# A change to a kernel

A Trainium2 kernel in raw Bass. Each change is traced through the code before it is run; then its result is given, and at the end why.

## The inputs

From the reference program:

~~~python
kernel_name = 'mk_gps_d2_gnn_r32_a1f4c3'
~~~

The reference program's inputs, by name, type and shape:

~~~text
x: float32 [3125, 256]
src: int32 [53125]
dst: int32 [53125]
L0_gnn_eps_down: float32 []
L0_gnn_W1_down: float32 [256, 64]
L0_gnn_lng_down: float32 [64]
L0_gnn_lnb_down: float32 [64]
L0_gnn_W2_down: float32 [64, 256]
L0_gnn_eps_up: float32 []
L0_gnn_W1_up: float32 [256, 64]
L0_gnn_lng_up: float32 [64]
L0_gnn_lnb_up: float32 [64]
L0_gnn_W2_up: float32 [64, 256]
L0_gnn_ln1_g: float32 [256]
L0_gnn_ln1_b: float32 [256]
L0_gnn_ln2_g: float32 [256]
L0_gnn_ln2_b: float32 [256]
L0_gnn_dir_emb: float32 [2, 256]
L0_mix_Wqkv: float32 [768, 256]
L0_mix_ln1_g: float32 [256]
L0_mix_ln1_b: float32 [256]
L0_mix_W1: float32 [256, 256]
L0_mix_b1: float32 [256]
L0_mix_W2: float32 [256, 256]
L0_mix_b2: float32 [256]
L0_mix_ln2_g: float32 [256]
L0_mix_ln2_b: float32 [256]
L0_ffn_gamma: float32 [256]
L0_ffn_beta: float32 [256]
L0_ffn_Wr: float32 [256, 8]
L0_ffn_br: float32 [8]
L0_ffn_W1: float32 [8, 256, 512]
L0_ffn_b1: float32 [8, 512]
L0_ffn_W2: float32 [8, 512, 256]
L0_ffn_b2: float32 [8, 256]
L1_gnn_W1: float32 [256, 256]
L1_gnn_b1: float32 [256]
L1_gnn_W2: float32 [256, 256]
L1_gnn_att_src: float32 [256]
L1_gnn_att_dst: float32 [256]
L1_gnn_b2: float32 [256]
L1_mix_Wq: float32 [256, 256]
L1_mix_Wkv: float32 [512, 256]
L1_mix_Wproj: float32 [256, 256]
L1_mix_bproj: float32 [256]
L1_ffn_gate_w: float32 [256, 16]
L1_ffn_gate_b: float32 [16]
L1_ffn_w1: float32 [16, 256, 512]
L1_ffn_w2: float32 [16, 256, 512]
L1_ffn_w3: float32 [16, 512, 256]
~~~

## The kernel

This version passes the check below. Parts that the changes do not touch are left out, as marked.

~~~python
from contextlib import ExitStack
import concourse.bass as bass
from concourse import mybir
F32 = mybir.dt.float32
BF16 = mybir.dt.bfloat16
F16 = mybir.dt.float16
I32 = mybir.dt.int32
ALU = mybir.AluOpType
ACT = mybir.ActivationFunctionType
AX = mybir.AxisListType
NODES = 3125
EDGES = 53125
C = 256
KC = C // 128
ROWS = 125
TILES = NODES // ROWS
GROUP = 5
GROUPS = TILES // GROUP
GROWS = GROUP * ROWS
# ... lines 20 to 24 left out
WINS = NODES // WIN
WPT = ROWS // WIN
CH = 128
CHUNKS = -(-EDGES // CH)
# ... lines 29 to 31 left out
CHUNK_ROWS = 512
DMA_ROWS = 112
START = 1
# ... lines 35 to 37 left out
def rows_dma(eng, out, in_, sem):
    eng.dma_start(out[0:DMA_ROWS], in_[0:DMA_ROWS]).then_inc(sem, 16)
    eng.dma_start(out[DMA_ROWS:ROWS], in_[DMA_ROWS:ROWS]).then_inc(sem, 16)
class Memory:
    def __init__(self, nc, stack, stage):
        self.nc, self.stack, self.stage = nc, stack, stage
# ... lines 44 to 46 left out
    def sb(self, name, shape, dt=F32):
        return self.stack.enter_context(self.nc.sbuf_tensor(f"{self.stage}_{name}", list(shape), dt))
    def ps(self, name, shape=(128, 512), dt=F32):
        return self.stack.enter_context(self.nc.psum_tensor(f"{self.stage}_{name}", list(shape), dt))
    def sem(self, name, start=START):
        self.sems.append(self.nc.alloc_semaphore(f"{self.stage}_{name}"))
        self.starts.append(start)
        return self.sems[-1]
    def block(self):
        for sem, start in zip(self.sems, self.starts):
# ... lines 57 to 62 left out
def carry(eng, m):
    eng.nop().then_inc(m.tick, 1)
# ... lines 65 to 79 left out
        last = nc.vector.scalar_tensor_tensor(out(u), out(u), rstd[:, u:u + 1], shift, ALU.mult, ALU.add)
# ... lines 81 to 99 left out
        last = nc.scalar.activation(dst[:, k, 4 * ROWS:GROWS], banks[2][:, k * ROWS:(k + 1) * ROWS], fn, **more)
# ... lines 101 to 110 left out
def two_by_two(eng, count, body):
    with eng.Fori(0, count // 2) as i:
        body(i * 2, 0, i)
        body(i * 2 + 1, 1, i)
    body(count - 1, 0, count // 2)
def overlapped(eng, count, early, late):
    for step in early:
# ... lines 118 to 154 left out
        xt = [m.sb(f"xt{i}", (128, KC, GROWS)) for i in range(2)]
# ... lines 156 to 159 left out
        ps_t = [m.ps(f"ps_t{i}") for i in range(3)]
# ... lines 161 to 166 left out
        t_done, xt_ready, y_done, y_used, kv_done, kv_read, kv_exp, key_ready, key_used = (
            m.sem(n) for n in ("t_done", "xt_ready", "y_done", "y_used", "kv_done", "kv_read", "kv_exp",
                               "key_ready", "key_used"))
# ... lines 170 to 307 left out
        w1, w2 = m.sb("w1", (128, KC, C)), m.sb("w2", (128, KC, C))
        b1 = m.sb("b1", (128, KC))
# ... lines 310 to 317 left out
        ps_t = [m.ps(f"ps_t{i}") for i in range(3)]
        ps_a = [m.ps(f"ps_a{i}") for i in range(2)]
        ps_o = [m.ps(f"ps_o{i}") for i in range(2)]
        w_in, qt_ready, a_done, a_used = (m.sem(n) for n in ("w_in", "qt_ready", "a_done", "a_used"))
        var_ready, std_ready = ([m.sem(n + str(i)) for i in range(2)] for n in ("var_ready", "std_ready"))
        x1_ready, t_done, x1t_ready, h_done, ht_ready, o_done, o_used = (
            m.sem(n) for n in ("x1_ready", "t_done", "x1t_ready", "h_done", "ht_ready", "o_done", "o_used"))
# ... lines 325 to 432 left out
def build_adjacency(nc, K, D):
    with ExitStack() as st:
# ... lines 435 to 454 left out
        ends = m.sb("ends", (1, 2, WINS))
        row = m.sb("row", (1, 2, WINS))
        table = m.sb("table", (1, WINS + 1), I32)
# ... lines 458 to 467 left out
        ps_t = [m.ps(f"ps_t{i}", (128, 1024), BF16) for i in range(4)]
        x_in, e_in, made, span_ready, spread, table_ready = (
# ... lines 470 to 507 left out
        def _(dve):
# ... lines 509 to 561 left out
            def tile(t, b, i):
                for w in range(WPT):
                    win, half = t * WPT + w, (b * WPT + w) % 2
                    first = dve.value_load(table[:, bass.ds(win, 1)], min_val=0, max_val=CHUNKS)
# ... lines 566 to 585 left out
            def tile(t, b, i):
                for w in range(WPT):
                    win = t * WPT + w
                    act.wait_ge(win_done, win + 3 + START)
                    if w == 0:
                        act.wait_ge(tile_used, t + 1 + START)
                    for bank, (a, z) in enumerate(((0, 20), (20, 25))):
                        last = nc.scalar.activation(
                            adj[b][:, a:z, w * WIN:(w + 1) * WIN],
                            ps_w[w % 2][bank][0:ROWS, 0:(z - a) * WIN].rearrange("p (s d) -> p s d", d=WIN),
                            ACT.Copy)
                    last.then_inc(win_read, 1)
                act.wait_ge(t_done, t + 1 + START)
                for n in range(4):
                    z = min((n + 1) * 8, TILES) - n * 8
                    last = nc.scalar.activation(
                        adj_t[b][:, n * 8 * ROWS:(n * 8 + z) * ROWS].rearrange("p (u s) -> p u s", s=ROWS),
                        ps_t[n][0:ROWS, 0:z * 128].rearrange("p (u s) -> p u s", s=128)[:, :, 0:ROWS], ACT.Copy)
                last.then_inc(t_read, 1)
# ... lines 605 to 638 left out
def load_tiles(sp, buffers, source, arrived, used):
    def load(t, c):
        rows_dma(sp, buffers[c], source[bass.ds(t, 1)].rearrange("t p n -> (t p) n"), arrived[c])
# ... lines 642 to 660 left out
        ps = [m.ps(f"ps{i}") for i in range(2)]
# ... lines 662 to 669 left out
            def tile(t, c, j):
                b = c % 2
                pe.wait_ge(arrived[c], (j + 1) * 32 + START)
                pe.wait_ge(used, (t if c == 0 else t - 1) + START)
                for s in range(TILES):
                    last = nc.tensor.matmul(ps[b][0:ROWS, 0:193], adj[c][:, s * ROWS:(s + 1) * ROWS],
                                            K.Yp[:, s, 0:193], start=(s == 0), stop=(s == TILES - 1))
                last.then_inc(done, 1)
# ... lines 678 to 680 left out
            def tile(t, b, i):
                dve.wait_ge(done, t + 1 + START)
                nc.vector.tensor_reduce(K.AGG[:, t, :], ps[b][0:ROWS, 0:192].rearrange("p (i f) -> p f i", i=3),
                                        AX.X, ALU.add)
                nc.vector.tensor_copy(K.DEG[:, bass.ds(t, 1)], ps[b][0:ROWS, 192:193]).then_inc(used, 1)
            two_by_two(dve, TILES, tile)
def gin_up(nc, K):
    cuts = [(a, min(a + 500, NODES)) for a in range(0, NODES, 500)]
    with ExitStack() as st:
# ... lines 690 to 692 left out
        ps = [m.ps(f"ps{i}") for i in range(7)]
        arrived = [m.sem(f"in{i}") for i in range(4)]
        used, summed, moved, turned = m.sem("used"), m.sem("summed"), m.sem("moved"), m.sem("turned")
# ... lines 696 to 703 left out
            def tile(t, b, i):
                pe.wait_ge(arrived[b], (i + 1) * 32 + START)
                for half in range(2):
                    for n, (a, z) in enumerate(cuts):
                        last = nc.tensor.matmul(ps[n][:, 0:z - a], K.Yp[:, t, half * 128:half * 128 + 128],
                                                adj_t[b][:, a:z], start=False, stop=False)
                last.then_inc(used, 1)
# ... lines 711 to 732 left out
def gin_tail(nc, K, stage, D, way, base, out):
    first = way == "down"
    with ExitStack() as st:
        m = Memory(nc, st, stage)
        w2 = m.sb("w2", (64, C))
# ... lines 738 to 740 left out
        wide = m.sb("wide", (ROWS, 2, C))
# ... lines 742 to 745 left out
        hid = m.sb("hid", (ROWS, GROUP, 64))
        hid_t = m.sb("hid_t", (64, GROWS))
        row = m.sb("row", (ROWS, GROUP, C))
        xt = m.sb("xt", (128, KC, GROWS))
        rest = m.sb("rest", (ROWS, GROUP, 64))
        ps_t = [m.ps(f"ps_t{i}") for i in range(3)]
        ps_h = [m.ps(f"ps_h{i}") for i in range(2)]
        ps_o = [m.ps(f"ps_o{i}") for i in range(2)]
        ps_y = m.ps("ps_y")
        w_in, hid_ready, h_done, hid_moved, o_done, o_used = (
            m.sem(n) for n in ("w_in", "hid_ready", "h_done", "hid_moved", "o_done", "o_used"))
        var_ready, std_ready = ([m.sem(n + str(i)) for i in range(2)] for n in ("var_ready", "std_ready"))
        row_ready, t_done, xt_ready, y_done, y_used = (
# ... lines 759 to 761 left out
        loads = 8 if first else 7
# ... lines 763 to 765 left out
            def tile(g, b, i):
                tiles = bass.ds(g * GROUP, GROUP)
                pool.wait_ge(o_used, (g if b == 0 else g - 1) * 3 + START)
                nc.gpsimd.tensor_tensor(base_d[b][:], base[:, tiles, :],
                                        direction[:].unsqueeze(1).broadcast_to([ROWS, GROUP, C]),
                                        ALU.add).then_inc(base_ready, 1)
                if first:
                    pool.wait_ge(row_ready, g + 1 + START)
                    nc.gpsimd.tensor_copy(out[:, tiles, :], row[:]).then_inc(row_saved, 1)
# ... lines 775 to 790 left out
        def _(dve):
# ... lines 792 to 801 left out
            def hidden(g, b):
# ... lines 803 to 809 left out
            def group(g, b, then):
# ... lines 811 to 818 left out
                for k, (lo, hi) in enumerate(PAIRS):
                    dve.wait_ge(o_done, g * 3 + k + 1 + START)
# ... lines 821 to 842 left out
        def _(act):
            def hidden(g, b):
                act.wait_ge(var_ready[0], g + 1 + START)
                nc.scalar.activation(std[:], var_eps[:], ACT.Sqrt).then_inc(std_ready[0], 1)
                act.wait_ge(h_done, g + 1 + START)
                nc.scalar.activation(hid_t[:, 0:500], ps_h[0][0:64, 0:500], ACT.Copy)
                nc.scalar.activation(hid_t[:, 500:625], ps_h[1][0:64, 0:125], ACT.Copy).then_inc(hid_moved, 1)
            def group(g, b, then):
# ... lines 851 to 854 left out
                if first:
                    act.wait_ge(t_done, g + 1 + START)
                    copy_transposed(nc, xt, ps_t).then_inc(xt_ready, 1)
# ... lines 858 to 860 left out
        def _(pe):
            def hidden(g, b):
                pe.wait_ge(hid_ready, g + 1 + START)
# ... lines 864 to 868 left out
                last.then_inc(h_done, 1)
            def group(g, b, then):
                pe.wait_ge(hid_moved, g + 1 + START)
                for k, (lo, hi) in enumerate(PAIRS):
# ... lines 873 to 876 left out
                    last.then_inc(o_done, 1)
                if not first:
                    then(0)
                else:
                    pe.wait_ge(row_ready, g + 1 + START)
                    pe.wait_ge(xt_ready, g + START)
                    transpose_group(nc, K, row, ps_t).then_inc(t_done, 1)
                    pe.wait_ge(xt_ready, g + 1 + START)
# ... lines 885 to 891 left out
            pe.wait_ge(w_in, loads * 16 + START)
            overlapped(pe, GROUPS, (hidden,), group)
class Experts:
# ... lines 895 to 903 stand in the diff
    with ExitStack() as st:
        m = Memory(nc, st, f"route{X.layer}")
        wr = m.sb("wr", (128, KC, E))
        bias = m.sb("bias", (ROWS, E))
        wide = m.sb("wide", (ROWS, 2, C))
        stats, mv = m.sb("stats", (ROWS, GROUP, 6)), m.sb("mv", (ROWS, GROUP, 2))
        var_eps, std, rstd = (m.sb(n, (ROWS, GROUP)) for n in ("var_eps", "std", "rstd"))
        row = [m.sb(f"row{i}", (ROWS, GROUP, C)) for i in range(2)]
        xt = m.sb("xt", (128, KC, GROWS))
# ... lines 913 to 919 left out
        keep = m.sb("keep", (ROWS, E, TILES))
        total = m.sb("total", (ROWS, E, TILES))
        run = m.sb("run", (ROWS, E, TILES))
        base = m.sb("base", (ROWS, 4, E))
        base_i = m.sb("base_i", (ROWS, E), I32)
        place = m.sb("place", (ROWS, TILES, E))
        picked = m.sb("picked", (ROWS, TILES, 2, E))
        slot_f = m.sb("slot_f", (ROWS, TILES, 2))
# ... lines 928 to 934 stand in the diff
        spare = m.sb("spare", (128, 1))
        place_f = m.sb("place_f", (128, 4, X.slot_tiles))
        low_hot = m.sb("low_hot", (ROWS, GROUP * 2, 128))
        high_hot = m.sb("high_hot", (ROWS, GROUP * 2, X.slot_tiles))
        ps_t = [m.ps(f"ps_t{i}") for i in range(3)]
        ps_l, ps_p, ps_s, ps_r = m.ps("ps_l"), m.ps("ps_p"), m.ps("ps_s"), m.ps("ps_r")
# ... lines 941 to 948 stand in the diff
        @block.sync
        def _(sp):
            sp.dma_start(wr[:], D[names[0]].rearrange("(k p) o -> p k o", p=128)).then_inc(w_in, 16)
            sp.dma_start(bias[:], D[names[1]].partition_broadcast(ROWS)).then_inc(w_in, 16)
# ... lines 953 to 966 stand in the diff
            pool.wait_ge(filled, 1 + START)
            nc.gpsimd.affine_select(out=below[:], in_=below[:], compare_op=ALU.is_gt, fill=0.0,
                                    base=0, pattern=[[1, ROWS]], channel_multiplier=-1)
            nc.gpsimd.iota(tile_no[:], [[128, X.slot_tiles]], base=0, channel_multiplier=0,
                           allow_small_or_imprecise_dtypes=True)
            nc.gpsimd.iota(spare[:], [[1, 1]], base=2 * NODES + 1, channel_multiplier=1,
                           allow_small_or_imprecise_dtypes=True)
            nc.gpsimd.iota(node[:], [[ROWS, TILES], [NODES, 2]], base=1, channel_multiplier=1,
                           allow_small_or_imprecise_dtypes=True).then_inc(made, 1)
        @block.vector
        def _(dve):
# ... lines 978 to 987 left out
            dve.wait_ge(w_in, loads * 16 + START)
            dve.wait_ge(made, 1 + START)
            def prepare(g, b):
                r = row[b]
                if not isinstance(g, int):
                    dve.wait_ge(t_done, (g - 1) + START)
                    dve.wait_ge(saved, (g - 1) * 32 + START)
# ... lines 995 to 1001 left out
            def choose(g, b, then):
# ... lines 1003 to 1005 left out
                v.tensor_tensor(logit[:], ps_l[0:ROWS, 0:GROUP * E].rearrange("p (u e) -> p u e", e=E),
                                bias[:].unsqueeze(1).broadcast_to([ROWS, GROUP, E]), ALU.add).then_inc(l_used, 1)
# ... lines 1008 to 1030 left out
            v.tensor_tensor(both[:], pick[:, :, 0, :], pick[:, :, 1, :], ALU.add).then_inc(picks_ready, 1)
# ... lines 1032 to 1034 left out
            dve.wait_ge(counted, 1 + START)
# ... lines 1036 to 1053 left out
            v.tensor_tensor(place[:], ps_p[0:ROWS, 0:TILES * E].rearrange("p (t e) -> p t e", e=E),
                            total[:].rearrange("p e t -> p t e"), ALU.add)
            v.tensor_tensor(passed[:], tile_no[0:1].unsqueeze(2).broadcast_to([1, X.slot_tiles, E]),
                            base[0:1, 2, :].unsqueeze(1).broadcast_to([1, X.slot_tiles, E]), ALU.is_ge)
            dve.drain()
            v.tensor_tensor(place[:], place[:], base[:, 3, :].unsqueeze(1).broadcast_to([ROWS, TILES, E]), ALU.add)
# ... lines 1060 to 1072 stand in the diff
            v.tensor_reduce(slot_f[:], picked[:], AX.X, ALU.add)
            dve.drain()
            v.tensor_copy(K.slot[:], slot_f[:].rearrange("p t n -> p (t n)"))
            dve.drain()
# ... lines 1077 to 1082 left out
            with dve.Fori(0, GROUPS) as g:
                dve.wait_ge(hot_used, g + START)
                for u in range(GROUP):
                    for n in range(2):
# ... lines 1087 to 1089 left out
                        v.tensor_scalar(high_hot[:, u * 2 + n, :], K.number_row[0:ROWS, 0:X.slot_tiles],
                                        part[:, 0, at], node_n[:, at],
                                        ALU.is_equal, ALU.mult).then_inc(hot_ready, 1)
            dve.wait_ge(rows_found, 1 + START)
# ... lines 1094 to 1104 left out
        def _(act):
# ... lines 1106 to 1108 left out
            def group(g, b, then):
# ... lines 1110 to 1112 left out
                copy_transposed(nc, xt, ps_t).then_inc(xt_ready, 1)
# ... lines 1114 to 1118 left out
        def _(pe):
            pe.wait_ge(w_in, loads * 16 + START)
            def group(g, b, i):
                pe.wait_ge(row_ready, g + 1 + START)
                pe.wait_ge(xt_ready, g + START)
                transpose_group(nc, K, row[b], ps_t).then_inc(t_done, 1)
                pe.wait_ge(xt_ready, g + 1 + START)
# ... lines 1126 to 1132 left out
            pe.wait_ge(picks_ready, 1 + START)
            flat = both[:].rearrange("p t e -> p (t e)")
            nc.tensor.matmul(ps_p[0:ROWS, 0:TILES * E], below[:], flat, start=True, stop=True)
            nc.tensor.matmul(ps_s[0:ROWS, 0:TILES * E], K.ones[0:ROWS, 0:ROWS], flat, start=True, stop=True).then_inc(counted, 1)
            zero_bank(nc, K, ps_r, X.slot_tiles, start=True)
            with pe.Fori(0, GROUPS) as g:
                for n in range(GROUP * 2):
                    pe.wait_ge(hot_ready, g * (GROUP * 2) + n + 1 + START)
                    last = nc.tensor.matmul(ps_r[:, 0:X.slot_tiles], low_hot[:, n, :], high_hot[:, n, :],
# ... lines 1142 to 1343 stand in the diff
        got = [m.sb(f"got{i}", (ROWS, 2, GROUP, C)) for i in range(3)]
        loaded = [m.sem(f"loaded{i}") for i in range(3)]
        added, stored = m.sem("added"), m.sem("stored")
        block = m.block()
# ... lines 1348 to 1370 left out
        def _(act):
            if result is not None:
# ... lines 1373 to 1376 left out
                act.wait_ge(stored, GROUPS * 32 + START)
# ... lines 1378 to 1392 left out
def mix_tail_l1(nc, K, D):
    with ExitStack() as st:
        m = Memory(nc, st, "mix1")
        w = m.sb("w", (128, KC, C))
        bias = m.sb("bias", (ROWS, C))
# ... lines 1398 to 1401 left out
        ps_t = [m.ps(f"ps_t{i}") for i in range(3)]
        ps_a = [m.ps(f"ps_a{i}") for i in range(2)]
        ps_o = [m.ps(f"ps_o{i}") for i in range(2)]
        w_in, qt_ready, a_done, a_used, att_ready, t_done, att_t_ready, o_done, o_used = (
# ... lines 1406 to 1409 left out
        def _(sp):
            sp.dma_start(w[:], D["L1_mix_Wproj"].rearrange("(k p) o -> p k o", p=128)).then_inc(w_in, 16)
            sp.dma_start(bias[:], D["L1_mix_bproj"].partition_broadcast(ROWS)).then_inc(w_in, 16)
# ... lines 1413 to 1488 left out
def gcn(nc, K, D):
    with ExitStack() as st:
        m = Memory(nc, st, "gcn")
        adj = [m.sb(f"adj{i}", (ROWS, TILES * ROWS), BF16) for i in range(4)]
        bias = m.sb("bias", (ROWS, C))
# ... lines 1494 to 1505 left out
            def tile(t, c, j):
                b = c % 2
                pe.wait_ge(arrived[c], (j + 1) * 32 + START)
                pe.wait_ge(used, (t if c == 0 else t - 1) + START)
                for s in range(TILES):
                    w = adj[c][:, s * ROWS:(s + 1) * ROWS]
                    nc.tensor.matmul(ps_a[b][0:ROWS, :], w, K.Yp[:, s, 0:512], start=(s == 0), stop=(s == TILES - 1))
                    last = nc.tensor.matmul(ps_b[b][0:ROWS, 0:C], w, K.Yp[:, s, 512:768],
                                            start=(s == 0), stop=(s == TILES - 1))
                last.then_inc(done, 1)
# ... lines 1516 to 1519 left out
            def tile(t, b, i):
                dve.wait_ge(done, t + 1 + START)
                nc.vector.tensor_tensor(acc[:], ps_a[b][0:ROWS, 0:C], K.Y[:, t, :], ALU.add)
                dve.drain()
                nc.vector.tensor_tensor(acc[:], acc[:], ps_a[b][0:ROWS, C:2 * C], ALU.add)
                dve.drain()
                nc.vector.tensor_tensor(acc[:], acc[:], ps_b[b][0:ROWS, 0:C], ALU.add).then_inc(used, 1)
                dve.drain()
                nc.vector.scalar_tensor_tensor(acc[:], acc[:], K.DINV[:, bass.ds(t, 1)], bias[:], ALU.mult, ALU.add)
                dve.drain()
                nc.vector.tensor_scalar(K.XN[:, t, :], acc[:], 0.0, None, ALU.max)
                dve.drain()
            two_by_two(dve, TILES, tile)
def gat_project(nc, K, D):
    with ExitStack() as st:
# ... lines 1535 to 1537 left out
        row = [m.sb(f"row{i}", (ROWS, GROUP, C)) for i in range(2)]
        xt = m.sb("xt", (128, KC, GROWS))
# ... lines 1540 to 1542 left out
        ps_t = [m.ps(f"ps_t{i}") for i in range(3)]
        ps_y = [m.ps(f"ps_y{i}") for i in range(2)]
        w_in, row_ready, t_done, xt_ready, y_done, y_used, src_ready, turned, line_ready, line_out, spread = (
# ... lines 1546 to 1593 left out
        def _(pe):
            pe.wait_ge(w_in, 48 + START)
            def group(g, b):
                rows = row[b]
                if isinstance(g, int):
                    rows = K.XN
# ... lines 1600 to 1615 left out
def gat(nc, K, D):
    quads = [(a, min(a + 4, TILES)) for a in range(0, TILES, 4)]
    NQ = len(quads)
    with ExitStack() as st:
# ... lines 1620 to 1625 left out
        bias = m.sb("bias", (ROWS, C))
        small = m.sb("small", (ROWS, 2, 8))
        acc = m.sb("acc", (ROWS, C))
        ps_t = [m.ps(f"ps_t{i}") for i in range(4)]
        ps_o = [m.ps(f"ps_o{i}") for i in range(2)]
        arrived = [m.sem(f"in{i}") for i in range(4)]
        b_in, scored, first_exp, exped, weighed, t_done, t_read, o_done, o_used = (
# ... lines 1633 to 1643 left out
        def _(dve):
# ... lines 1645 to 1679 left out
            def step(j, r):
# ... lines 1681 to 1734 left out
        def _(act):
            def exponentials(t, b):
# ... lines 1737 to 1739 left out
                nc.scalar.activation(prob[b][:], score[b][:], ACT.Exp, bias=cell(b, shift1)).then_inc(first_exp, 1)
# ... lines 1741 to 1743 left out
            def move(t):
                for n, (a, z) in enumerate(quads):
                    act.wait_ge(t_done, t * NQ + n + 1 + START)
                    nc.scalar.activation(prob_t[:, a * ROWS:z * ROWS], ps_t[n % 4][0:ROWS, 0:(z - a) * ROWS],
                                         ACT.Copy).then_inc(t_read, 1)
# ... lines 1749 to 1760 left out
        def _(pe):
            def tile(t, b, i):
                pe.wait_ge(weighed, t + 1 + START)
                for n, (a, z) in enumerate(quads):
                    pe.wait_ge(t_read, t * NQ + max(n - 3, 0) + START)
                    for s in range(a, z):
                        last = nc.tensor.transpose(ps_t[n % 4][0:ROWS, (s - a) * ROWS:(s - a + 1) * ROWS],
                                                   prob[b][:, s * ROWS:(s + 1) * ROWS], K.ident_f[0:ROWS, 0:ROWS])
                    last.then_inc(t_done, 1)
                pe.wait_ge(o_used, (t if b == 0 else t - 1) + START)
                for n, (a, z) in enumerate(quads):
                    pe.wait_ge(t_read, t * NQ + n + 1 + START)
                    for s in range(a, z):
                        last = nc.tensor.matmul(ps_o[b][0:ROWS, 0:C], prob_t[:, s * ROWS:(s + 1) * ROWS],
                                                K.Y[:, s, :], start=(s == 0), stop=(s == TILES - 1))
                last.then_inc(o_done, 1)
# ... lines 1777 to 1779 left out
def program(nc, D, result):
    X0, X1 = Experts(0), Experts(1)
    slots = 128 * max(X0.slot_tiles, X1.slot_tiles)
    K = Kept()
    K.adj = nc.dram_tensor("adjacency", (TILES, ROWS, TILES * ROWS), BF16).ap()
    K.adj_t = nc.dram_tensor("adjacency_t", (TILES, ROWS, NODES), BF16).ap()
    K.rows_dram = nc.dram_tensor("expert_rows", (TILES, ROWS, C), F32).ap()
    K.pair = nc.dram_tensor("pair", (2 * NODES + 128, C), F32).ap()
    K.src_line = nc.dram_tensor("src_line", (TILES, ROWS), F32).ap()
    with ExitStack() as all_:
        def sb(stack, name, shape, dt=F32):
            return stack.enter_context(nc.sbuf_tensor(name, list(shape), dt))
        K.X = sb(all_, "X", (ROWS, TILES, C))
        K.ident_f, K.ident_b = sb(all_, "ident_f", (128, 128)), sb(all_, "ident_b", (128, 128), BF16)
        K.number_row, K.number_f = sb(all_, "number_row", (128, 128), F16), sb(all_, "number_f", (128, 128))
        K.zeros, K.ones = sb(all_, "zeros", (1, 512)), sb(all_, "ones", (128, 128))
# ... lines 1796 to 1802 stand in the diff
        with ExitStack() as layer:
            K.XN, K.X1 = sb(layer, "XN0", (ROWS, TILES, C)), sb(layer, "X1", (ROWS, TILES, C))
            K.QT = sb(layer, "QT0", (128, KC, NODES))
            K.Y, K.AGG = sb(layer, "Y0", (ROWS, TILES, 64)), sb(layer, "AGG", (ROWS, TILES, 64))
            K.Yp = sb(layer, "Yp0", (ROWS, TILES, 256), BF16)
            front(nc, K, "front0", D["L0_gnn_W1_down"], 64, D["L0_mix_Wkv"], D["L0_mix_Wq"], None)
            mix_tail_l0(nc, K, D)
            gin_down(nc, K)
# ... lines 1811 to 1818 stand in the diff
            with ExitStack() as early:
                K.QT = sb(early, "QT1", (128, KC, NODES))
                K.Yp = sb(early, "Yp1", (ROWS, TILES, 3 * C), BF16)
                degree_scale(nc, K)
                front(nc, K, "front1", D["L1_gnn_W1"], C, D["L1_mix_Wkv"], D["L1_mix_Wq"], K.DINV)
                mix_tail_l1(nc, K, D)
                gcn(nc, K, D)
# ... lines 1826 to 1833 stand in the diff
    a = {k: np.ascontiguousarray(v) for k, v in inputs.items()}
    wqkv = a.pop("L0_mix_Wqkv")
    a["L0_mix_Wq"] = np.ascontiguousarray(wqkv[:C].T)
    a["L0_mix_Wkv"] = np.ascontiguousarray(wqkv[C:].T)
# ... lines 1838 to 1848 left out
    rows = np.full(CHUNK_ROWS * CH, NODES, np.int32)
# ... lines 1850 to 1858 left out
    D = {k[3:]: nc.dram_tensor(k, v.shape, mybir.dt.from_np(v.dtype), kind="ExternalInput").ap()
         for k, v in arrays.items()}
# ... lines 1861 to 1864 left out
~~~

## The check

Each version is built for the chip and then run in the instruction-level simulator with its race detector on. The run must end, and the outputs must be finite and agree with the reference within bounds. A version can fail by a data race, a semaphore race, a deadlock, NaN or inf, wrong values, a read of memory that it has not written, or a refusal by the build. The simulator fills memory that was never written with NaN and refuses most reads of bytes that still belong to an earlier tile.

## Change 1, to the kernel above

~~~diff
--- before.py
+++ after.py
@@ -895,9 +895,28 @@
     def __init__(self, layer):
         self.layer = layer
         self.n = 8 if layer == 0 else 16
-        self.slot_tiles = 2 * NODES // 128 + self.n
-        self.slot_tiles += 1 - self.slot_tiles % 2
+        self.slot_tiles = (2 * NODES + self.n * 127) // 128
+        assert self.slot_tiles % 4 == 0
         self.hidden = 512
+        self.ring = 8
+        self.parts = 4 if layer == 0 else 3
+        self.up_width = KC * self.hidden + (self.hidden // 128 if layer == 0 else 0)
+        self.down_width = self.hidden // 128 * C + (C if layer == 0 else 0)
+    def keep(self, stack, sb):
+        self.ups = [sb(stack, f"up{self.layer}_{i}", (128, self.ring, self.up_width)) for i in range(1 + self.layer)]
+        self.downs = sb(stack, f"down{self.layer}", (128, self.ring, self.down_width))
+    def load(self, sp, D, e, place, sem):
+        names = ("L0_ffn_W1",) if self.layer == 0 else ("L1_ffn_w1", "L1_ffn_w2")
+        wide = KC * self.hidden
+        for ups, name in zip(self.ups, names):
+            sp.dma_start(ups[:, place, 0:wide].rearrange("p (k h) -> p k h", k=KC),
+                         D[name][e].rearrange("(k p) h -> p k h", p=128)).then_inc(sem, 16)
+        tall = self.hidden // 128 * C
+        sp.dma_start(self.downs[:, place, 0:tall].rearrange("p (k h) -> p k h", h=C),
+                     D["L0_ffn_W2" if self.layer == 0 else "L1_ffn_w3"][e].rearrange("(k p) h -> p k h", p=128)).then_inc(sem, 16)
+        if self.layer == 0:
+            sp.dma_start(self.ups[0][:, place, wide:], D["L0_ffn_b1"][e]).then_inc(sem, 16)
+            sp.dma_start(self.downs[:, place, tall:], D["L0_ffn_b2"][e].partition_broadcast(128)).then_inc(sem, 16)
 def route(nc, K, D, X):
     E, L0 = X.n, X.layer == 0
     names = ("L0_ffn_Wr", "L0_ffn_br") if L0 else ("L1_ffn_gate_w", "L1_ffn_gate_b")
@@ -928,7 +947,7 @@
         tile_no = m.sb("tile_no", (ROWS, X.slot_tiles))
         passed = m.sb("passed", (1, X.slot_tiles, E))
         owner = m.sb("owner", (1, X.slot_tiles))
-        fresh = m.sb("fresh", (1, X.slot_tiles))
+        turn = m.sb("turn", (1, 3, X.slot_tiles))
         part_i = m.sb("part_i", (ROWS, 2, TILES * 2), I32)
         part = m.sb("part", (ROWS, 2, TILES * 2))
         node = m.sb("node", (ROWS, TILES, 2))
@@ -941,8 +960,9 @@
         w_in, var_ready, std_ready, row_ready, saved, t_done, xt_ready, l_done, l_used, gap_ready, grown_ready = (
             m.sem(n) for n in ("w_in", "var_ready", "std_ready", "row_ready", "saved", "t_done", "xt_ready",
                                "l_done", "l_used", "gap_ready", "grown_ready"))
-        picks_ready, counted, made, filled, hot_ready, hot_used, rows_found = (
-            m.sem(n) for n in ("picks_ready", "counted", "made", "filled", "hot_ready", "hot_used", "rows_found"))
+        picks_ready, counted, made, filled, hot_ready, hot_used, rows_found, weights_in = (
+            m.sem(n) for n in ("picks_ready", "counted", "made", "filled", "hot_ready", "hot_used", "rows_found",
+                               "weights_in"))
         block = m.block()
         loads = 4 if L0 else 2
         norms = 2 if L0 else 1
@@ -953,14 +973,20 @@
             if L0:
                 sp.dma_start(wide[:, 0, :], D["L0_ffn_gamma"].partition_broadcast(ROWS)).then_inc(w_in, 16)
                 sp.dma_start(wide[:, 1, :], D["L0_ffn_beta"].partition_broadcast(ROWS)).then_inc(w_in, 16)
-            def save(g, b, i):
+            def weights(e):
+                X.load(sp, D, e, e, weights_in)
+            shares = [X.ring * n // (GROUPS + 1) for n in range(GROUPS + 2)]
+            for e in range(shares[1]):
+                weights(e)
+            for g in range(GROUPS):
                 sp.wait_ge(row_ready, g + 1 + START)
-                rows_dma(sp, K.rows_dram[bass.ds(g * GROUP, GROUP)].rearrange("t p c -> p t c"), row[b], saved)
+                rows_dma(sp, K.rows_dram[g * GROUP:(g + 1) * GROUP].rearrange("t p c -> p t c"), row[g % 2], saved)
+                for e in range(shares[g + 1], shares[g + 2]):
+                    weights(e)
                 sp.wait_ge(saved, g * 32 + 32 + START)
                 carry(sp, m)
-            two_by_two(sp, GROUPS, save)
-            sp.wait_ge(saved, GROUPS * 32 + START)
             sp.wait_ge(w_in, loads * 16 + START)
+            sp.wait_ge(weights_in, X.ring * X.parts * 16 + START)
         @block.gpsimd
         def _(pool):
             nc.gpsimd.memset(below[:], 1.0).then_inc(filled, 1)
@@ -1060,13 +1086,19 @@
             v.tensor_reduce(owner[:], passed[:], AX.X, ALU.add)
             dve.drain()
             v.tensor_scalar(owner[:], owner[:], float(E - 1), None, ALU.min)
-            v.memset(fresh[:], 1.0)
-            dve.drain()
-            v.tensor_copy(K.owner[:, 0:X.slot_tiles], owner[:])
-            v.tensor_tensor(fresh[:, 2:X.slot_tiles], owner[:, 2:X.slot_tiles], owner[:, 0:X.slot_tiles - 2],
-                            ALU.not_equal)
-            dve.drain()
-            v.tensor_copy(K.fresh[:, 0:X.slot_tiles], fresh[:])
+            dve.drain()
+            if L0:
+                v.tensor_copy(K.place[:, 0:X.slot_tiles], owner[:])
+            else:
+                v.tensor_scalar(turn[:, 0, :], owner[:], float(X.ring), -float(X.ring), ALU.is_ge, ALU.mult)
+                v.tensor_scalar(turn[:, 1, :], owner[:], 1.0 - X.ring, 0.0, ALU.add, ALU.max)
+                v.tensor_scalar(base[:, 0, :], base[:, 2, :], 1.0 / 128, None, ALU.mult)
+                dve.drain()
+                v.tensor_tensor(turn[:, 2, :], owner[:], turn[:, 0, :], ALU.add)
+                v.tensor_copy(K.loads[:, 0:X.slot_tiles], turn[:, 1, :])
+                v.tensor_copy(K.ends[:, 0:E], base[0:1, 0, :])
+                dve.drain()
+                v.tensor_copy(K.place[:, 0:X.slot_tiles], turn[:, 2, :])
             for n in range(2):
                 v.tensor_tensor(picked[:, :, n, :], pick[:, :, n, :], place[:], ALU.mult)
             dve.drain()
@@ -1142,202 +1174,208 @@
                                             start=False, stop=False)
                 last.then_inc(hot_used, 1)
             zero_bank(nc, K, ps_r, X.slot_tiles, start=False).then_inc(rows_found, 1)
-def ahead(eng, count, early, late):
-    early(0, 0, 0)
-    with eng.Fori(0, count // 2) as i:
-        early(i * 2 + 1, 1, i)
-        late(i * 2, 0, i)
-        early(i * 2 + 2, 0, i + 1)
-        late(i * 2 + 1, 1, i)
-    late(count - 1, 0, count // 2)
+LAG = 4
+def in_steps(eng, count, first, step):
+    first()
+    with eng.Fori(0, count // 4 - 1) as i:
+        for r in range(4):
+            step(i * 4 + r, r, i)
+    for r in range(4):
+        step(count - 4 + r, r, count // 4 - 1)
+def is_tile(t, X):
+    return not isinstance(t, int) or t < X.slot_tiles
 def experts(nc, K, D, X):
     L0, H = X.layer == 0, X.hidden
     HB = H // 128
     with ExitStack() as st:
         m = Memory(nc, st, f"experts{X.layer}")
-        rows = [m.sb(f"rows{i}", (128, C)) for i in range(2)]
+        rows = [m.sb(f"rows{i}", (128, C)) for i in range(4)]
         xt = [m.sb(f"xt{i}", (128, KC, 128)) for i in range(2)]
-        w1 = [m.sb(f"w1_{i}", (128, KC, H)) for i in range(2)]
-        w2 = [m.sb(f"w2_{i}", (128, KC, H)) for i in range(2)]
-        w3 = [m.sb(f"w3_{i}", (128, HB, C)) for i in range(2)]
-        b1 = [m.sb(f"b1_{i}", (128, HB)) for i in range(2)]
-        b2 = [m.sb(f"b2_{i}", (128, C)) for i in range(2)]
+        ups = [[m.sb(f"up{n}_{i}", (128, X.up_width)) for n in range(len(X.ups))] for i in range(2)]
+        downs = [m.sb(f"down{i}", (128, X.down_width)) for i in range(2)]
         gate = [m.sb(f"gate{i}", (128, HB * 128)) for i in range(2)]
         hid = [m.sb(f"hid{i}", (128, HB * 128)) for i in range(2)]
-        out = [m.sb(f"out{i}", (128, C)) for i in range(2)]
-        ps_t = m.ps("ps_t")
-        ps_h = [m.ps(f"ps_h{i}") for i in range(2)]
-        ps_g = [m.ps(f"ps_g{i}") for i in range(2)]
+        out = [m.sb(f"out{i}", (128, C)) for i in range(4)]
+        ps_t = [m.ps(f"ps_t{i}") for i in range(2)]
+        ps_h = [[m.ps(f"ps_h{n}_{i}") for n in range(len(X.ups))] for i in range(2)]
         ps_o = [m.ps(f"ps_o{i}") for i in range(2)]
-        rows_in = [m.sem(f"rows_in{i}", start=0) for i in range(2)]
-        scattered = [m.sem(f"scattered{i}", start=0) for i in range(2)]
-        out_free = m.sem("out_free", start=2)
-        up_in, gate_in, down_in = ([m.sem(f"{n}{i}") for i in range(2)] for n in ("up_in", "gate_in", "down_in"))
-        w1_used, rows_used, xt_ready, h_done, h_ready, hid_ready, o_done, out_ready = (
-            m.sem(n) for n in ("w1_used", "rows_used", "xt_ready", "h_done", "h_ready", "hid_ready", "o_done", "out_ready"))
+        rows_in = [m.sem(f"rows_in{i}", start=0) for i in range(4)]
+        scattered = [m.sem(f"scattered{i}", start=0) for i in range(4)]
+        weights_in = [m.sem(f"weights_in{i}", start=LAG) for i in range(2)]
+        turned, xt_ready, h_done, h_ready, hid_ready, o_done, out_ready, out_free = (
+            m.sem(n, start=LAG) for n in ("turned", "xt_ready", "h_done", "h_ready", "hid_ready", "o_done", "out_ready", "out_free"))
+        landed, up_copied, down_copied = (m.sem(n, start=LAG) for n in ("landed", "up_copied", "down_copied"))
         block = m.block()
-        names = ("L0_ffn_W1", None, "L0_ffn_W2") if L0 else ("L1_ffn_w1", "L1_ffn_w2", "L1_ffn_w3")
-        UP, DOWN = (2 if L0 else 1) * 16, (2 if L0 else 1) * 16
+        def place_of(eng, t):
+            return eng.value_load(K.place[:, bass.ds(t, 1)], min_val=0, max_val=X.ring - 1)
         @block.sync
         def _(sp):
-            def tile(t, b, i):
-                e = sp.value_load(K.owner[:, bass.ds(t, 1)], min_val=0, max_val=X.n - 1)
-                one = bass.ds(e, 1)
-                fresh = sp.value_load(K.fresh[:, bass.ds(t, 1)], min_val=0, max_val=1)
-                def matrix(buf, name, sem):
-                    sp.dma_start(buf[b][:], D[name][one].rearrange("e (k p) h -> p (e k) h", p=128)).then_inc(sem[b], 16)
-                sp.wait_ge(h_done if L0 else w1_used, t + START)
-                if L0:
-                    sp.wait_ge(hid_ready, t + START)
+            for e in range(X.ring, X.n):
+                end = sp.value_load(K.ends[:, e - X.ring:e - X.ring + 1], min_val=0, max_val=X.slot_tiles)
+                sp.wait_ge(up_copied, end + LAG)
                 carry(sp, m)
-                with sp.If(fresh > 0):
-                    matrix(w1, names[0], up_in)
-                    if L0:
-                        sp.dma_start(b1[b][:], D["L0_ffn_b1"][one].rearrange("e p h -> p (e h)")).then_inc(up_in[b], 16)
-                with sp.Else():
-                    sp.nop().then_inc(up_in[b], UP)
-                if not L0:
-                    sp.wait_ge(h_done, t + START)
-                    carry(sp, m)
-                    with sp.If(fresh > 0):
-                        matrix(w2, names[1], gate_in)
-                    with sp.Else():
-                        sp.nop().then_inc(gate_in[b], 16)
-                sp.wait_ge(o_done, t + START)
-                if L0:
-                    sp.wait_ge(out_ready, t + START)
+                sp.wait_ge(down_copied, end + LAG)
                 carry(sp, m)
-                with sp.If(fresh > 0):
-                    matrix(w3, names[2], down_in)
-                    if L0:
-                        sp.dma_start(b2[b][:], D["L0_ffn_b2"][one].rearrange("e o -> (e o)").partition_broadcast(128)).then_inc(down_in[b], 16)
-                with sp.Else():
-                    sp.nop().then_inc(down_in[b], DOWN)
-            two_by_two(sp, X.slot_tiles, tile)
+                X.load(sp, D, e, e - X.ring, weights_in[e % 2])
+                if e > X.ring:
+                    sp.wait_ge(weights_in[(e - 1) % 2], ((e - 1 - X.ring) // 2 + 1) * X.parts * 16 + LAG)
+                    sp.nop().then_inc(landed, 1)
+            if X.n > X.ring:
+                sp.wait_ge(weights_in[(X.n - 1) % 2], (X.n - X.ring) // 2 * X.parts * 16 + LAG)
+                sp.nop().then_inc(landed, 1)
         @block.gpsimd
         def _(pool):
             table = K.rows_dram.rearrange("t p c -> (t p) c")
             def gather(t):
-                pool.wait_ge(rows_used, t + START)
-                carry(pool, m)
+                if t >= 4:
+                    pool.wait_ge(turned, t - 3 + LAG)
+                    carry(pool, m)
                 nc.gpsimd.indirect_dma_start(
-                    out=rows[t % 2][:], out_offset=None, in_=table,
-                    in_offset=bass.IndirectOffsetOnAxis(ap=K.slot_src[:, t:t + 1], axis=0)).then_inc(rows_in[t % 2], 16)
+                    out=rows[t % 4][:], out_offset=None, in_=table,
+                    in_offset=bass.IndirectOffsetOnAxis(ap=K.slot_src[:, t:t + 1], axis=0)).then_inc(rows_in[t % 4], 16)
             def scatter(t):
-                pool.wait_ge(out_ready, t + 2 + START)
+                pool.wait_ge(out_ready, t + 1 + LAG)
                 carry(pool, m)
                 nc.gpsimd.indirect_dma_start(
                     out=K.pair[:], out_offset=bass.IndirectOffsetOnAxis(ap=K.slot_dst[:, t:t + 1], axis=0),
-                    in_=out[t % 2][:], in_offset=None).then_inc(scattered[t % 2], 16)
+                    in_=out[t % 4][:], in_offset=None).then_inc(scattered[t % 4], 16)
             for t in range(4):
                 gather(t)
             for t in range(X.slot_tiles):
                 if t:
-                    pool.wait_ge(scattered[(t - 1) % 2], ((t - 1) // 2 + 1) * 16)
+                    pool.wait_ge(scattered[(t - 1) % 4], ((t - 1) // 4 + 1) * 16)
                     pool.nop().then_inc(out_free, 1)
                 scatter(t)
                 if t + 4 < X.slot_tiles:
                     gather(t + 4)
-            for b in range(2):
-                pool.wait_ge(scattered[b], (X.slot_tiles + 1 - b) // 2 * 16)
+            for b in range(4):
+                pool.wait_ge(scattered[b], X.slot_tiles // 4 * 16)
         @block.tensor
         def _(pe):
-            pe.nop().then_inc(rows_used, 1)
-            pe.nop().then_inc(w1_used, 1)
-            pe.nop().then_inc(h_done, 1)
-            pe.nop().then_inc(hid_ready, 1)
-            pe.nop().then_inc(o_done, 1)
-            def turn(t, b, i):
-                pe.wait_ge(rows_in[b], (i + 1) * 16)
-                pe.wait_ge(xt_ready, t + START)
+            def turn(t, r, i):
+                pe.wait_ge(rows_in[r % 4], (i + r // 4 + 1) * 16)
                 for k in range(KC):
-                    last = nc.tensor.transpose(ps_t[:, k * 128:(k + 1) * 128], rows[b][:, k * 128:(k + 1) * 128],
+                    last = nc.tensor.transpose(ps_t[r % 2][:, k * 128:(k + 1) * 128], rows[r % 4][:, k * 128:(k + 1) * 128],
                                                K.ident_f[:])
-                last.then_inc(rows_used, 1)
-            def up(t, b, i):
-                pe.wait_ge(xt_ready, t + 1 + START)
-                pe.wait_ge(up_in[b], (i + 1) * UP + START)
-                for w, ps in ((w1, ps_h),) if L0 else ((w1, ps_h), (w2, ps_g)):
-                    if w is w2:
-                        last.then_inc(w1_used, 1)
-                        pe.wait_ge(gate_in[b], (i + 1) * 16 + START)
+                last.then_inc(turned, 1)
+            def up(t, r):
+                b = r % 2
+                pe.wait_ge(up_copied, t + 1 + LAG)
+                pe.wait_ge(xt_ready, t + 1 + LAG)
+                for w, ps in zip(ups[b], ps_h[b]):
                     for h in range(HB):
                         for k in range(KC):
-                            last = nc.tensor.matmul(ps[b][:, h * 128:(h + 1) * 128],
-                                                    w[b][:, k, h * 128:(h + 1) * 128], xt[b][:, k, :],
-                                                    start=(k == 0), stop=(k == KC - 1))
+                            last = nc.tensor.matmul(ps[:, h * 128:(h + 1) * 128],
+                                                    w[:, k * H + h * 128:k * H + (h + 1) * 128],
+                                                    xt[b][:, k, :], start=(k == 0), stop=(k == KC - 1))
                 last.then_inc(h_done, 1)
-            def down(t, b, i):
-                pe.wait_ge(hid_ready, t + 2 + START)
-                pe.wait_ge(down_in[b], (i + 1) * DOWN + START)
-                pe.wait_ge(out_ready, t + START)
+            def down(t, r):
+                b = r % 2
+                pe.wait_ge(down_copied, t + 1 + LAG)
+                pe.wait_ge(hid_ready, t + 1 + LAG)
+                if not isinstance(t, int) or t >= 2:
+                    pe.wait_ge(out_ready, t - 1 + LAG)
                 for h in range(HB):
-                    last = nc.tensor.matmul(ps_o[b][:, 0:C], hid[b][:, h * 128:(h + 1) * 128], w3[b][:, h, :],
-                                            start=(h == 0), stop=(h == HB - 1))
+                    last = nc.tensor.matmul(ps_o[b][:, 0:C], hid[b][:, h * 128:(h + 1) * 128],
+                                            downs[b][:, h * C:(h + 1) * C], start=(h == 0), stop=(h == HB - 1))
                 last.then_inc(o_done, 1)
-            last = X.slot_tiles - 1
-            turn(0, 0, 0)
-            up(0, 0, 0)
-            turn(1, 1, 0)
-            with pe.Fori(0, (last - 2) // 2) as i:
-                up(i * 2 + 1, 1, i)
-                turn(i * 2 + 2, 0, i + 1)
-                down(i * 2, 0, i)
-                up(i * 2 + 2, 0, i + 1)
-                turn(i * 2 + 3, 1, i + 1)
-                down(i * 2 + 1, 1, i)
-            up(last - 1, 1, last // 2 - 1)
-            turn(last, 0, last // 2)
-            down(last - 2, 0, last // 2 - 1)
-            up(last, 0, last // 2)
-            down(last - 1, 1, last // 2 - 1)
-            down(last, 0, last // 2)
+            def first():
+                turn(0, 0, 0)
+                up(0, 0)
+                turn(1, 1, 0)
+            def step(t, r, i):
+                if is_tile(t + 1, X):
+                    up(t + 1, r + 1)
+                if is_tile(t + 2, X):
+                    turn(t + 2, r + 2, i)
+                down(t, r)
+            in_steps(pe, X.slot_tiles, first, step)
         @block.scalar
         def _(act):
-            def move(t, b, i):
-                act.wait_ge(rows_used, t + 2 + START)
-                nc.scalar.activation(xt[b][:].rearrange("p k s -> p (k s)"), ps_t[:, 0:C], ACT.Copy).then_inc(xt_ready, 1)
-            def activate(t, b, i):
-                act.wait_ge(h_done, t + 2 + START)
+            def move(t, r):
+                act.wait_ge(turned, t + 1 + LAG)
+                nc.scalar.activation(xt[r % 2][:].rearrange("p k s -> p (k s)"), ps_t[r % 2][:, 0:C],
+                                     ACT.Copy).then_inc(xt_ready, 1)
+            def activate(t, r):
+                b = r % 2
+                act.wait_ge(h_done, t + 1 + LAG)
                 if L0:
-                    act.wait_ge(up_in[b], (i + 1) * UP + START)
-                    act.wait_ge(o_done, t + START)
+                    if not isinstance(t, int) or t >= 2:
+                        act.wait_ge(o_done, t - 1 + LAG)
                     for h in range(HB):
-                        last = nc.scalar.activation(hid[b][:, h * 128:(h + 1) * 128], ps_h[b][:, h * 128:(h + 1) * 128],
-                                                    ACT.Gelu, bias=b1[b][:, h:h + 1])
+                        last = nc.scalar.activation(hid[b][:, h * 128:(h + 1) * 128], ps_h[b][0][:, h * 128:(h + 1) * 128],
+                                                    ACT.Gelu, bias=ups[b][0][:, KC * H + h:KC * H + h + 1])
                     last.then_inc(hid_ready, 1)
                 else:
-                    act.wait_ge(hid_ready, t + START)
-                    nc.scalar.activation(gate[b][:], ps_h[b][:], ACT.Silu).then_inc(h_ready, 1)
-            last = X.slot_tiles - 1
-            move(0, 0, 0)
-            move(1, 1, 0)
-            activate(0, 0, 0)
-            with act.Fori(0, (last - 2) // 2) as i:
-                move(i * 2 + 2, 0, i + 1)
-                activate(i * 2 + 1, 1, i)
-                move(i * 2 + 3, 1, i + 1)
-                activate(i * 2 + 2, 0, i + 1)
-            move(last, 0, last // 2)
-            activate(last - 1, 1, last // 2 - 1)
-            activate(last, 0, last // 2)
+                    if not isinstance(t, int) or t >= 2:
+                        act.wait_ge(hid_ready, t - 1 + LAG)
+                    nc.scalar.activation(gate[b][:], ps_h[b][0][:], ACT.Silu).then_inc(h_ready, 1)
+            def copy_down(t, r):
+                place = place_of(act, t)
+                act.wait_ge(up_copied, t + 1 + LAG)
+                if not isinstance(t, int) or t >= 2:
+                    act.wait_ge(o_done, t - 1 + LAG)
+                    if L0:
+                        act.wait_ge(out_ready, t - 1 + LAG)
+                nc.scalar.activation(downs[r % 2][:], X.downs[:, bass.ds(place, 1), :].rearrange("p e w -> p (e w)"),
+                                     ACT.Copy).then_inc(down_copied, 1)
+            def first():
+                move(0, 0)
+                copy_down(0, 0)
+                move(1, 1)
+                activate(0, 0)
+                copy_down(1, 1)
+            def step(t, r, i):
+                if is_tile(t + 2, X):
+                    move(t + 2, r + 2)
+                if is_tile(t + 1, X):
+                    activate(t + 1, r + 1)
+                if is_tile(t + 2, X):
+                    copy_down(t + 2, r + 2)
+            in_steps(act, X.slot_tiles, first, step)
         @block.vector
         def _(dve):
-            dve.nop().then_inc(out_ready, 1)
-            def product(t, b, i):
+            def copy_up(t, r):
+                place = place_of(dve, t)
                 if not L0:
-                    dve.wait_ge(h_ready, t + 1 + START)
-                    dve.wait_ge(o_done, t + START)
-                    nc.vector.tensor_tensor(hid[b][:], gate[b][:], ps_g[b][:], ALU.mult).then_inc(hid_ready, 1)
-            def result(t, b, i):
-                dve.wait_ge(o_done, t + 2 + START)
-                dve.wait_ge(out_free, t + 1)
+                    loads = dve.value_load(K.loads[:, bass.ds(t, 1)], min_val=0, max_val=X.n - X.ring)
+                    dve.wait_ge(landed, loads + LAG)
+                if not isinstance(t, int) or t >= 2:
+                    dve.wait_ge(h_done, t - 1 + LAG)
+                    if L0:
+                        dve.wait_ge(hid_ready, t - 1 + LAG)
+                for n in range(len(X.ups)):
+                    last = nc.vector.tensor_copy(ups[r % 2][n][:],
+                                                 X.ups[n][:, bass.ds(place, 1), :].rearrange("p e w -> p (e w)"))
+                last.then_inc(up_copied, 1)
+            def product(t, r):
+                b = r % 2
+                if not L0:
+                    dve.wait_ge(h_ready, t + 1 + LAG)
+                    if not isinstance(t, int) or t >= 2:
+                        dve.wait_ge(o_done, t - 1 + LAG)
+                    nc.vector.tensor_tensor(hid[b][:], gate[b][:], ps_h[b][1][:], ALU.mult).then_inc(hid_ready, 1)
+            def result(t, r):
+                dve.wait_ge(o_done, t + 1 + LAG)
+                if not isinstance(t, int) or t >= 4:
+                    dve.wait_ge(out_free, t - 3 + LAG)
                 if L0:
-                    dve.wait_ge(down_in[b], (i + 1) * DOWN + START)
-                    nc.vector.tensor_tensor(out[b][:], ps_o[b][:, 0:C], b2[b][:], ALU.add).then_inc(out_ready, 1)
+                    nc.vector.tensor_tensor(out[r % 4][:], ps_o[r % 2][:, 0:C], downs[r % 2][:, HB * C:],
+                                            ALU.add).then_inc(out_ready, 1)
                 else:
-                    nc.vector.tensor_copy(out[b][:], ps_o[b][:, 0:C]).then_inc(out_ready, 1)
-            ahead(dve, X.slot_tiles, product, result)
+                    nc.vector.tensor_copy(out[r % 4][:], ps_o[r % 2][:, 0:C]).then_inc(out_ready, 1)
+            def first():
+                copy_up(0, 0)
+                copy_up(1, 1)
+                product(0, 0)
+                copy_up(2, 2)
+            def step(t, r, i):
+                if is_tile(t + 1, X):
+                    product(t + 1, r + 1)
+                if is_tile(t + 3, X):
+                    copy_up(t + 3, r + 3)
+                result(t, r)
+            in_steps(dve, X.slot_tiles, first, step)
 def combine(nc, K, X, result):
     with ExitStack() as st:
         m = Memory(nc, st, f"combine{X.layer}")
@@ -1796,7 +1834,7 @@
         K.DEG, K.DINV, K.AT_DST = (sb(all_, n, (ROWS, TILES)) for n in ("DEG", "DINV", "AT_DST"))
         K.slot, K.gate = sb(all_, "slot", (ROWS, TILES * 2), I32), sb(all_, "gate", (ROWS, TILES, 2))
         K.slot_src, K.slot_dst = (sb(all_, n, (128, slots // 128), I32) for n in ("slot_src", "slot_dst"))
-        K.owner, K.fresh = sb(all_, "owner", (1, 128), I32), sb(all_, "fresh", (1, 128), I32)
+        K.place, K.loads, K.ends = (sb(all_, n, (1, 64), I32) for n in ("place", "loads", "ends"))
         K.kv = sb(all_, "kv", (128, KC, KVW))
         constants(nc, K)
         build_adjacency(nc, K, D)
@@ -1811,8 +1849,10 @@
             gin_tail(nc, K, "gin_down", D, "down", K.XN, K.X1)
             gin_up(nc, K)
             gin_tail(nc, K, "gin_up", D, "up", K.X1, None)
-        route(nc, K, D, X0)
-        experts(nc, K, D, X0)
+        with ExitStack() as ffn:
+            X0.keep(ffn, sb)
+            route(nc, K, D, X0)
+            experts(nc, K, D, X0)
         combine(nc, K, X0, None)
         with ExitStack() as layer:
             K.XN, K.Y = sb(layer, "XN1", (ROWS, TILES, C)), sb(layer, "Y1", (ROWS, TILES, C))
@@ -1826,8 +1866,10 @@
             K.SRC = sb(layer, "SRC", (ROWS, NODES))
             gat_project(nc, K, D)
             gat(nc, K, D)
-        route(nc, K, D, X1)
-        experts(nc, K, D, X1)
+        with ExitStack() as ffn:
+            X1.keep(ffn, sb)
+            route(nc, K, D, X1)
+            experts(nc, K, D, X1)
         combine(nc, K, X1, result)
 def lay_out(inputs):
     import numpy as np
~~~

### Trace

1. Hunks in order.
 - `Experts`: `slot_tiles`, `ring = 8`, `parts`, widths, `keep` (resident `ups`, `downs`), `load`.
 - `route`: `fresh` becomes `turn`; `weights_in` is added; the sync stream is unrolled and issues weight loads; the vector stream writes `K.place`, `K.loads`, `K.ends` and reuses `base[:, 0, :]`.
 - `experts`: rewritten with a depth-4 ring for `rows`/`out`, depth 2 for the rest, two `ps_t` banks and semaphores starting at `LAG = 4`.
 - `program`: new index tables and an `ffn` stack around `route` and `experts`.

2. Shapes. Layer 0: (6250 + 8·127)//128 = 7266//128 = 56. Layer 1: (6250 + 16·127)//128 = 8282//128 = 64. Both divide by 4. Summing ceil(c/128) over experts cannot exceed these floors, so every row has a slot. `K.place` has 64 columns, and `slots // 128` is 64.

3. Space. Layer 1 `keep`: two `ups` of 8·1024·4 = 32768 bytes plus `downs` at 32768 make 98304 bytes per partition. `experts` adds rows 4096, xt 2048, ups 16384, downs 8192, gate 4096, hid 4096, out 4096: 43008. With `K.X` at 25600 the sum is about 167 KB, and the remaining kept tensors are small against roughly 208 KiB. PSUM in layer 1: 2 `ps_t` + 4 `ps_h` + 2 `ps_o` = 8 banks, exactly what the Trainium skill's PSUM page gives.

4. `load` views. `ups[:, place, 0:wide]` is (128, 1024), split k=2; the source `(k p) h -> p k h` is (128, 2, 512). `downs` is (128, 4, 256) on both sides. Layer 0 adds b1 (128, 4) and b2 broadcast to (128, 256). That is 4 DMAs in layer 0 and 3 in layer 1, equal to `parts`. Every column that the later whole-width copies read is therefore written.

5. Route sync stream. `shares` is 0, 1, 2, 4, 5, 6, 8: expert 0 first, then 1; 2–3; 4; 5; 6–7. All eight are issued and the last wait asks for `X.ring * X.parts * 16`, the full total, so no partial count is taken for completion. The removed `saved` wait at GROUPS·32 = 160 is met by the g = 4 wait of 4·32+32. Each g waits for its own 32 before the next store, so the vector wait `(g - 1) * 32` stays unambiguous.

6. Route tables. `owner` is 0..E-1 after the min and a drain. Layer 1: owner 3 gives turn0 = 0, place 3, loads max(3-7, 0) = 0; owner 8 gives -8, place 0, loads 1; owner 15 gives place 7, loads 8. `tile_no` counts 128 per tile and is compared with `base[:, 2, :]`, so that row holds inclusive ends in slots, and /128 gives exact tile ends. Drains separate each write from its reader. `base[:, 0, :]` is overwritten; the later printed lines read only its new value, into `K.ends`, while lines 1077–1082 are left out.

7. Loops. `in_steps` runs 13 dynamic trips in layer 0 (t = 0..51) and 15 in layer 1 (0..59), then four static steps. At dynamic t = 0 a wait such as `t - 3 + LAG` is 1, already met by the start of 4. At the tail `is_tile` drops t+1, t+2, t+3 beyond the last tile. `turn(t+2, r+2, i)` with r = 2 uses `rows[0]` and (i+1+1)·16, the right round.

8. Does `turn` lose its protection of `ps_t`, as its `xt_ready` wait is gone? `turn(t+2)` follows `up(t+1)` on the same stream, whose `pe.wait_ge(xt_ready, t + 1 + LAG)` means move(t) has read that bank. For `xt`, move(t) waits on `turned` of t, and the matmuls of up(t-2) precede it; the skill's TensorE page says matmuls complete in program order.

9. Does `up(t)` overwrite `ps_h` before it was read? down(t-2) is earlier on TensorE and waited `hid_ready` ≥ t-1+LAG. In layer 1 that is product(t-2), which itself followed `h_ready`; in layer 0 it is the activation. Both readers are covered.

10. Remaining reuse.
 - `ups`: copy_up(t) waits `h_done` t-1 and, in layer 0, `hid_ready`, because the Gelu reads the bias columns.
 - `downs`: copy_down waits `o_done` t-1 and, in layer 0, `out_ready` for the b2 columns.
 - `hid`: `o_done` t-1. `gate`: `hid_ready` t-1. `ps_o`: `out_ready` t-1.
 - `out`: `out_free` t-3 means scatters 0..t-4 have landed.
 - `rows`: gather(t) waits `turned` t-3.

11. Ring refill. e = 8 waits `up_copied` and `down_copied` up to end[0], loads place 0, and increments `weights_in[0]`. e = 9 uses `weights_in[1]`, then waits `weights_in[0]` ≥ 48+LAG before `landed` rises. e = 10 reuses `weights_in[0]` only after that wait. The last wait is (16-8)//2·48 = 192 for 9, 11, 13, 15. So no two outstanding loads share a semaphore. copy_up waits `landed`; copy_down inherits that through `up_copied`.

12. Can the refill deadlock? `landed` = 1 needs the e = 9 load issued, thus end[1] tiles copied. Tiles below end[7] have owner ≤ 7 and need no landing. Worst skew: end[1] = T, with tile T owned by 8. The vector stream stops at copy_up(T), in step T-3. copy_down(T-1) needs up_copied T, met, and down(T-3), which needs product(T-3) and result(T-5), both earlier. So `down_copied` reaches T and the sync stream proceeds.

13. Ordinary progress. First trips: turn0, move0, copy_up0, up0, turn1, activate0, product0, copy_up2; then up1, turn2, down0. In middle step t, copy_up(t+3) needs up(t+1), ahead of down(t); copy_down(t+2) needs down(t) and, in layer 0, result(t), which follows copy_up(t+3), whose `hid_ready` came from activate(t+1), earlier on ScalarE. The pool's gather(t+4) needs scatter(t), result(t) and turn(t), all earlier. No cycle appears. At the end `scattered` totals 14·16 and 16·16 match.

14. Operands. Register-offset slices of SBUF feed VectorE and ScalarE copies, SBUF to SBUF; PSUM inputs go to those engines only, one PSUM tensor each. The sync block is empty in layer 0, which leaves nothing to wait on. Other users of the removed `ahead` would be in lines left out; none is printed.

15. Weighing. No printed line yields a fault. The riskiest new access is the refill of the ring while tiles copy from it; `sp.wait_ge(down_copied, end + LAG)` with its `up_copied` twin closes the overwrite, and `dve.wait_ge(landed, loads + LAG)` closes the read. The version is expected to pass.

Verdict before the run: it passes the check (chance of passing: 82 in 100).

### Result

The version passed the check. It also gave the right result on a Trainium2 chip.

## Why change 1 passed

A near version failed with a data race:

~~~text
RaceCondition: Single-core race (core 0)
WRITE(pair) without proper synchronization with prior op WRITE(pair) that updates experts0_scattered0 to 224, but this WRITE only waited on experts0_scattered0 >= 208 since its last clear or decrement (234 increments before that are not counted). Both are SDMA packets (numbered per (queue, engine) ring, over the whole run, in the order their producers registered them): prior is packet #108 on SWDGE queue 0 (qPoolDynamic) engine 8; current is packet #109 on SWDGE queue 0 (qPoolDynamic) engine 8: same ring (engine 8), but no packet from #108 up to (not including) #109 carries DMB or WB, and a bi [cut]
[cut]
~~~

From that version to this one:

~~~diff
--- before.py
+++ after.py
@@ -1243,6 +1243,6 @@
                 gather(t)
             for t in range(X.slot_tiles):
-                if t >= 2:
-                    pool.wait_ge(scattered[(t - 2) % 4], ((t - 2) // 4 + 1) * 16)
+                if t:
+                    pool.wait_ge(scattered[(t - 1) % 4], ((t - 1) // 4 + 1) * 16)
                     pool.nop().then_inc(out_free, 1)
                 scatter(t)
~~~

The place most easily broken is the row of scatters into `K.pair`. All go out on the Pool queue, and `out` now has four buffers, so buffer reuse alone would let several be in flight. What orders them is `pool.wait_ge(scattered[(t - 1) % 4], ((t - 1) // 4 + 1) * 16)` ahead of `scatter(t)`.

The near version waited for scatter t-2 instead. Its message names a prior write that takes `experts0_scattered0` to 224 = 14·16, which is tile 52. The later write had only 208 = 13·16, which is tile 48, awaited at t = 50. At t = 53 that version waits on `scattered[3]`, so the later write is likely scatter 53; t = 54 would already have waited for 224.

The rule comes from the message, and the Trainium skill's DMA page agrees: one ring or queue does not order two DMAs' writes to the same bytes; a wait for the earlier one's full completion count does. The shared bytes are likely rows past the 6250 real ones, where empty slots go (`spare` starts at `2 * NODES + 1`); the lines that build `K.slot_dst` are left out. In this version t = 53 waits for 224 on `scattered[0]`. The kernel before the change held the same one-behind wait on two semaphores.

The trace in hindsight. The forecast was right. Steps 7 to 13, which follow each buffer, semaphore and the refill to a closing line, carried it. 

One gap remains: step 10 reads `out_free` only as protection for the `out` buffers. That two scatters write the same `K.pair` was never asked, so the wait on t-1 was not recognised as an ordering of writes.

The clean run settles step 12's doubt about the refill for this input, and that the space fits. Step 6 left open lines 1077–1082, which might read `base[:, 0, :]`; the right result leaves no sign that they do.

To carry over. When a change deepens the buffers behind scatter DMAs, check separately the wait that frees the source buffer and the wait that orders writes to a shared destination: wherever two scatters can name the same row, the earlier one must be complete before the later is issued, as by a wait for its full completion count.
